# A change to a kernel

A Trainium2 kernel in raw Bass. Each change is traced through the code before it is run; then its result is given, and at the end why.

## The inputs

The reference program's inputs, by name, type and shape:

~~~text
x: float32 [50000, 128]
src: int32 [50000]
dst: int32 [50000]
edge_attr_70: float32 [50000, 70]
edge_weight: float32 [50000]
L0_gnn_W_self0: float32 [128, 128]
L0_gnn_W_neigh0: float32 [128, 128]
L0_gnn_b0: float32 [128]
L0_gnn_W_self1: float32 [128, 128]
L0_gnn_W_neigh1: float32 [128, 128]
L0_gnn_b1: float32 [128]
L1_gnn_Wf: float32 [449, 128]
L1_gnn_bf: float32 [128]
L1_gnn_Wq: float32 [128, 128]
L1_gnn_Wk: float32 [128, 128]
L1_gnn_Wa: float32 [128, 1]
L1_gnn_Wu: float32 [128, 128]
L1_gnn_bu: float32 [128]
L2_gnn_W: float32 [128, 128]
L2_gnn_b: float32 [128]
L2_gnn_bn_gamma: float32 [128]
L2_gnn_bn_beta: float32 [128]
L2_gnn_ln_gamma: float32 [128]
L2_gnn_ln_beta: float32 [128]
L3_gnn_W: float32 [3, 128, 128]
L3_gnn_b: float32 [3, 128]
~~~

## The kernel

This version passes the check below. Parts that the changes do not touch are left out, as marked.

~~~python
from contextlib import ExitStack
import concourse.bass as bass
from concourse import mybir
F32 = mybir.dt.float32
BF16 = mybir.dt.bfloat16
F16 = mybir.dt.float16
I32 = mybir.dt.int32
ALU = mybir.AluOpType
ACT = mybir.ActivationFunctionType
AX = mybir.AxisListType
P = 128
N_REAL = 50000
D = 128
TILES = 392
NP = TILES * P
STEPS = 2 * TILES
GT = 4
GROUPS = TILES // GT
RING = 7
SPARE = 16
HALF = 4
REGION = 8
# ... lines 23 to 28 stand in the diff
DEPTH = GT
AHEAD = 2
EPS = 1e-5
WARM = 16
CHUNKS = [(c * P, min(P, TILES - c * P)) for c in range((TILES + P - 1) // P)]
class Signal:
    def __init__(self, handle, base=WARM):
        self.sem, self.base = handle, base
    def at(self, n):
        return n + self.base
    def advance(self, n):
# ... lines 40 to 43 left out
    def mark(self, ins):
        ins.then_inc(self.counter.sem, 1)
        self.n += 1
        return self.counter.at(self.start + self.n)
    def wait(self, value=None):
        self.eng.wait_ge(self.counter.sem, self.counter.at(self.start + self.n) if value is None else value)
class Signals:
    def __init__(self, make):
# ... lines 52 to 66 left out
        self.out_ready = sig("out_ready")
# ... lines 68 to 71 left out
        self.part_ready = sig("part_ready")
# ... lines 73 to 77 left out
        self.k_ready = sig("k_ready")
        self.q_ready = sig("q_ready")
        self.prod_ready = sig("prod_ready")
        self.u_ready = sig("u_ready")
        self.um_ready = sig("um_ready")
        self.a_ready = sig("a_ready")
        self.g_ready = sig("g_ready")
        self.z_ready = sig("z_ready")
        self.first_add = sig("first_add")
        self.second_add = sig("second_add")
# ... lines 88 to 93 stand in the diff
    def sb(name, shape, dt=F32):
        return ctx.enter_context(nc.sbuf_tensor(name, shape, dt))
    def sig(name, base=WARM):
        return Signal(ctx.enter_context(nc.semaphore(name)), base)
    def dram(name, shape, dt=F32):
        return nc.dram_tensor(name, shape, dt, kind="Internal").ap()
    k.ps = ctx.enter_context(nc.psum_tensor("ps", [P, 8, 512], F32))
    k.ident = sb("ident", [P, P])
    k.iota = sb("iota", [P, P])
    k.w = {n: sb("w_" + n, [P, P]) for n in
# ... lines 104 to 113 left out
    k.rel = {o: sb("rel_" + o, [P, STEPS + SPT]) for o in ("dst", "src")}
    k.keep = {o: sb("keep_" + o, [P, STEPS + SPT]) for o in ("dst", "src")}
    k.weight = sb("weight_dst", [P, STEPS + SPT])
    k.idx = {o: sb("idx_" + o, [P, TILES + SLOTS], I32) for o in ("dst", "src")}
    k.edge_src = sb("edge_src", [P, TILES + SLOTS], I32)
    k.edge_dst = sb("edge_dst", [P, TILES + SLOTS], I32)
    k.ctl_slot = {o: sb("ctl_slot_" + o, [1, STEPS], I32) for o in ("dst", "src")}
    k.ctl_out = {o: sb("ctl_out_" + o, [1, 2, STEPS // 2], I32) for o in ("dst", "src")}
    k.ctl_ready = {o: sb("ctl_ready_" + o, [1, STEPS // REGION], I32) for o in ("dst", "src")}
    k.ctl_free = {o: sb("ctl_free_" + o, [1, GROUPS], I32) for o in ("dst", "src")}
    k.ctl_step = sb("ctl_step", [1, STEPS // REGION, 2, REGION], I32)
    k.ctl_need = sb("ctl_need", [1, STEPS // REGION, 5], I32)
    k.ctl_added = sb("ctl_added", [1, GROUPS], I32)
    k.ctl_last = sb("ctl_last", [1, GROUPS], I32)
# ... lines 128 to 131 left out
    k.table = [dram(f"table{n}", [NP, D]) for n in range(2)]
    k.agg = dram("agg", [NP + SPARE * P, D])
    k.agg_src = dram("agg_src", [NP + SPARE * P, ZW])
# ... lines 135 to 137 left out
    k.rec = {"dst": dram("rec_dst", [NP, 4]), "src": dram("rec_src", [NP, 2])}
# ... lines 139 to 152 left out
def constants_and_loads(k, ins):
# ... lines 154 to 170 left out
        to = k.b_row[name] if name in k.b_row else k.b[name][:, 0, :]
        loads.append((to[:, :], b.partition_broadcast(P)))
    sp_loads = loads[len(k.act_store):]
    first = k.sp_store + k.sp_dma + k.sp_second
    sp_signals = first + [k.sp_second[n % RING] for n in range(len(sp_loads) - len(first))]
    for signal in k.act_store + sp_signals:
        signal.advance(16)
    with ExitStack() as ctx:
        lane_i = ctx.enter_context(nc.sbuf_tensor("lane_i", [P, P], I32))
        diff_i = ctx.enter_context(nc.sbuf_tensor("diff_i", [P, P], I32))
# ... lines 181 to 183 left out
        def _(sp):
            for signal, (to, of) in zip(sp_signals, sp_loads):
                sp.dma_start(to, of).then_inc(signal.sem, 16)
            for signal in first:
# ... lines 188 to 195 left out
        def _(pool):
            pool.iota(lane_i[:, :], pattern=[[1, P]], base=0, channel_multiplier=0).then_inc(made, 1)
            pool.iota(diff_i[:, :], pattern=[[1, P]], base=0, channel_multiplier=-1).then_inc(made, 1)
            for n, signal in enumerate(k.pool_dma + k.pool_pair):
# ... lines 200 to 207 left out
        def _(dve):
            dve.wait_ge(made, 2)
            dve.tensor_copy(k.iota[:, :], lane_i[:, :])
            dve.tensor_scalar(k.ident[:, :], diff_i[:, :], 0.0, None, ALU.is_equal)
            dve.memset(k.eps[:, :], EPS)
            for signal in first + k.act_store:
# ... lines 214 to 219 left out
def prepare(k, ins):
    with ExitStack() as ctx:
        starts = {o: ctx.enter_context(k.nc.sbuf_tensor("starts_" + o, [P, TILES + 1], F32))
                  for o in ("src", "dst")}
        order_edges(k, ins, starts)
        for n, o in enumerate(("src", "dst")):
            plan_steps(k, n, o, starts[o])
def order_edges(k, ins, starts):
    nc, s = k.nc, k.s
    keys = ("src", "dst")
    with ExitStack() as ctx:
        def sb(name, shape, dt=F32):
            return ctx.enter_context(nc.sbuf_tensor(name, shape, dt))
        def sem(name):
# ... lines 234 to 241 stand in the diff
        ew_part = [sb(f"ew_part{n}", [P, TILES]) for n in range(3)]
        rest = [sb(f"ew_rest{n}", [P, TILES]) for n in range(2)]
        bins_i = sb("bins_i", [P, TILES + 1], I32)
        edge_i = sb("edge_i", [P, TILES], I32)
        bins = sb("bins", [P, TILES + 1], F16)
        lanes = sb("lanes", [P, P], F16)
        tri_i = sb("tri_i", [P, P], I32)
        before = sb("before", [P, P], BF16)
        from_on = sb("from_on", [P, P], BF16)
        onehot = sb("onehot_tile", [P, DEPTH, 2, TILES], BF16)
        lane_hot = sb("lane_hot", [P, DEPTH, 4, P], BF16)
        products = sb("products", [P, 2, GT, TILES], BF16)
        rec = {"dst": sb("recs_dst", [P, TILES, 4]), "src": sb("recs_src", [P, TILES, 2])}
        pos = sb("pos", [P, 2, 2, GT])
        pos_i = sb("pos_i", [P, 2, 2, GT], I32)
        pos_t = sb("pos_t", [P, 2, 2, GT], I32)
        pos_l = sb("pos_l", [P, 2, 2, GT], I32)
        place = sb("place", [P, 2, 2, GT], I32)
        staged = {"dst": sb("staged_dst", [P, 2, GT, 4]), "src": sb("staged_src", [P, 2, GT, 2])}
        iotas, loaded, prepared = sem("iotas"), sem("loaded"), sem("prepared")
        count_ps = {"src": k.ps[:, 0, 0:TILES + 1], "dst": k.ps[:, 1, 0:TILES + 1]}
        deg_ps = [k.ps[:, 2, 0:TILES], k.ps[:, 3, 0:TILES]]
        with nc.Block() as block:
            @block.sync
            def _(sp):
                sp.dma_start(k.edge_src[:, 0:TILES], ins["src"].rearrange("(p t) -> p t", p=P)).then_inc(loaded, 16)
                sp.dma_start(k.edge_dst[:, 0:TILES], ins["dst"].rearrange("(p t) -> p t", p=P)).then_inc(loaded, 16)
# ... lines 269 to 275 left out
            @block.vector
            def _(dve):
                c = Chain(k.dve_chain, dve)
                dve.wait_ge(iotas, 3)
                dve.tensor_copy(bins[:, :], bins_i[:, :])
                dve.tensor_copy(lanes[:, :], bins_i[:, 0:P])
                dve.tensor_scalar(before[:, :], tri_i[:, :], 0.0, None, ALU.is_gt)
                dve.tensor_scalar(from_on[:, :], tri_i[:, :], 0.0, None, ALU.is_le)
                dve.tensor_copy(rec["src"][:, :, 1], edge_i[:, :])
                dve.memset(rec["dst"][:, :, 3], 0.0)
                for o in keys:
# ... lines 287 to 296 stand in the diff
                c.wait()
                for o in keys:
# ... lines 299 to 305 stand in the diff
                c.wait()
                c.mark(dve.tensor_copy(part_b[:, :], rest[0][:, :]))
                c.wait()
                c.mark(dve.tensor_copy(ew_part[1][:, :], part_b[:, :]))
                c.wait()
                c.mark(dve.tensor_tensor(rest[1][:, :], rest[0][:, :], ew_part[1][:, :], ALU.subtract))
                c.wait()
                c.mark(dve.tensor_copy(part_b[:, :], rest[1][:, :]))
                c.wait()
                ins_ = c.mark(dve.tensor_copy(ew_part[2][:, :], part_b[:, :]))
# ... lines 316 to 318 left out
        tile_starts(k, keys, tile_i, bins, count_ps, starts)
        hot_ready, lane_ready, ranks_ready, weighted_ready = s.onehot_ready, s.part_ready, s.mm_done, s.w_ready
        ranked, counted = s.acc_done, s.step_done
        with nc.Block() as block:
            @block.vector
            def _(dve):
                per = 6
                def tile_hot(t, b, n, used):
                    if used:
                        dve.wait_ge(counted.sem, counted.at(t - (DEPTH - 1)))
                    dve.tensor_scalar(onehot[:, b, n, :], bins[:, 0:TILES], tile_f[keys[n]][:, bass.ds(t, 1)],
                                      None, ALU.is_equal).then_inc(hot_ready.sem, 1)
                def lanes_hot(t, b):
                    dve.tensor_scalar(lane_hot[:, b, 0, :], lanes[:, :], lane_f[:, bass.ds(t, 1)], None,
                                      ALU.is_equal).then_inc(lane_ready.sem, 1)
                def group(g, half, first):
                    c = Chain(k.dve_chain, dve, g, per)
                    for q in range(GT):
                        t = g * GT + q
                        ahead, b = t + AHEAD, (q + AHEAD) % DEPTH
                        if q == 0 and not first:
                            dve.wait_ge(k.pool_pair[half].sem, scattered(g, half))
                        for n, o in enumerate(keys):
                            dve.wait_ge(ranks_ready.sem, ranks_ready.at(t * 2 + n + 1))
                            dve.tensor_tensor_reduce(
                                products[:, n, q, :], onehot[:, q, n, :], count_ps[o][:, 0:TILES], 1.0, 0.0,
                                ALU.mult, ALU.add, pos[:, half, n, q:q + 1]).then_inc(ranked.sem, 1)
                        if q == GT - 1:
                            dve.wait_ge(ranked.sem, ranked.at((g + 1) * GT * 2))
                            c.mark(dve.tensor_copy(pos_i[:, half, :, :], pos[:, half, :, :]))
                            for o in keys:
                                c.mark(dve.tensor_copy(staged[o][:, half, :, :], rec[o][:, bass.ds(g * GT, GT), :]))
                        used = not first or q >= DEPTH - AHEAD
                        tile_hot(ahead, b, 0, used)
                        if q == GT - 1:
                            c.wait()
                            c.mark(dve.tensor_scalar(pos_t[:, half, :, :], pos_i[:, half, :, :], 7, None,
                                                     ALU.arith_shift_right))
                            c.mark(dve.tensor_scalar(pos_l[:, half, :, :], pos_i[:, half, :, :], 127, None,
                                                     ALU.bitwise_and))
# ... lines 359 to 361 left out
                    c.mark(dve.scalar_tensor_tensor(place[:, half, :, :], pos_l[:, half, :, :], float(TILES),
                                                    pos_t[:, half, :, :], ALU.mult, ALU.add))
# ... lines 364 to 372 left out
                with dve.Fori(1, GROUPS // 2) as it:
# ... lines 374 to 389 left out
            def _(act):
                with act.Fori(0, TILES // DEPTH) as it:
                    for b in range(DEPTH):
                        t = it * DEPTH + b
                        act.wait_ge(lane_ready.sem, lane_ready.at(t + 1))
                        for part in range(3):
                            act.activation(lane_hot[:, b, 1 + part, :], lane_hot[:, b, 0, :], ACT.Copy,
                                           scale=ew_part[part][:, bass.ds(t, 1)]).then_inc(weighted_ready.sem, 1)
# ... lines 398 to 401 left out
            def _(pe):
                def degrees(t, b, first):
                    for part in range(4):
# ... lines 405 to 408 left out
                        mm = pe.matmul(deg_ps[min(part, 1)], lane_hot[:, b, part, :], onehot[:, b, 1, :],
                                       start=first and part < 2, stop=True, skip_group_check=True)
                    mm.then_inc(counted.sem, 1)
                def tile(t, b, first):
                    for n, o in enumerate(keys):
                        if not (first and b == 0):
                            pe.wait_ge(ranked.sem, ranked.at(t * 2 + n - 1))
                            pe.matmul(count_ps[o][:, 0:TILES], from_on[:, :], onehot[:, (b - 1) % DEPTH, n, :],
                                      start=False, stop=True, skip_group_check=True)
                        pe.wait_ge(hot_ready.sem, hot_ready.at(t * 2 + n + 1))
                        pe.matmul(count_ps[o][:, 0:TILES], before[:, :], onehot[:, b, n, :], start=False,
                                  stop=True, skip_group_check=True).then_inc(ranks_ready.sem, 1)
                    if not (first and b == 0):
                        degrees(t - 1, (b - 1) % DEPTH, first and b == 1)
# ... lines 423 to 451 left out
def tile_starts(k, keys, tile_i, bins, count_ps, starts):
    nc, s = k.nc, k.s
    LOW = 16
    JOINT = 4
    HIGH = P // JOINT
    PARTS = 7
    cut = TILES // PARTS
    with ExitStack() as ctx:
        def sb(name, shape, dt=F32):
            return ctx.enter_context(nc.sbuf_tensor(name, shape, dt))
# ... lines 462 to 464 left out
        first_i, first = sb("first_i", [P, LOW], I32), sb("first_f", [P, LOW])
        counts = sb("counts", [P, 2, LOW])
        bins_f = sb("bins_f", [P, TILES + 1])
        after = sb("after", [P, 4, TILES + 1])
        ones = sb("ones_starts", [P, P])
        counted, tiles_made, starts_done = (ctx.enter_context(nc.semaphore(n)) for n in (
            "highs_lows_counted", "tiles_made", "starts_done"))
        with nc.Block() as block:
# ... lines 473 to 476 left out
            def _(dve):
# ... lines 478 to 503 left out
                for n in range(2):
                    dve.wait_ge(s.step_done.sem, s.step_done.at(2 * PARTS - 1 + n))
                    for block_ in range(JOINT):
                        lanes = slice(block_ * HIGH, (block_ + 1) * HIGH)
# ... lines 508 to 510 left out
                for n in range(2):
                    for l in range(LOW):
                        if n * LOW + l >= 4:
                            dve.wait_ge(s.mm_done.sem, s.mm_done.at(n * LOW + l - 3))
                        dve.tensor_scalar(after[:, l % 4, :], bins_f[:, :], first[:, l:l + 1],
                                          counts[:, n, l:l + 1], ALU.is_gt, ALU.mult
                                          ).then_inc(s.part_ready.sem, 1)
# ... lines 518 to 522 left out
            def _(pe):
                def count(part, first):
                    for n in range(2):
                        pe.wait_ge(s.onehot_ready.sem, s.onehot_ready.at(part * 2 + n + 1))
                        for m in range(0, cut, JOINT):
                            mm = pe.matmul(k.ps[:, 4 + n, 0:JOINT * LOW],
# ... lines 529 to 531 left out
                        mm.then_inc(s.step_done.sem, 1)
# ... lines 533 to 535 left out
                for n, o in enumerate(keys):
                    for l in range(LOW):
                        pe.wait_ge(s.part_ready.sem, s.part_ready.at(n * LOW + l + 1))
                        pe.matmul(count_ps[o], ones[:, :], after[:, l % 4, :], start=(l == 0), stop=True,
                                  skip_group_check=True).then_inc(s.mm_done.sem, 1)
# ... lines 541 to 544 left out
def plan_steps(k, number, o, starts):
    nc, s = k.nc, k.s
    with ExitStack() as ctx:
        def sb(name, shape, dt=F32):
            return ctx.enter_context(nc.sbuf_tensor(f"{name}_{o}", shape, dt))
        def sem(name):
            return ctx.enter_context(nc.semaphore(f"{name}_{o}"))
# ... lines 552 to 558 left out
        last = sb("last", [P, 2, 4])
# ... lines 560 to 565 left out
        ones = sb("ones_f", [P, P])
# ... lines 567 to 580 left out
        with nc.Block() as block:
            @block.sync
            def _(sp):
                sp.dma_start(recs[:, :, :], k.rec[o].rearrange("(p t) c -> p t c", p=P)).then_inc(loaded, 16)
                sp.wait_ge(last_ready, 1)
                for c in range(4):
                    sp.dma_start(k.last_step_dram[number, c * P:(c + 1) * P].rearrange("(p a) -> p a", a=1),
                                 last[:, 0, c:c + 1]).then_inc(last_out, 16)
# ... lines 589 to 730 left out
            def _(pe):
                pe.wait_ge(loaded, 16)
                for v, value in enumerate(values):
                    for n, (first, size) in enumerate(CHUNKS):
                        mm = pe.transpose(k.ps[0:size, v, n * P:(n + 1) * P], value[:, first:first + size],
                                          k.ident[:, :])
                    mm.then_inc(transposed, 1)
                pe.wait_ge(ready, 1)
                pe.wait_ge(copied, 1)
                for h in range(2):
                    cut = slice(h * half, (h + 1) * half)
                    jobs = [(2, ones, gt), (4, node_t, chosen)] + ([(6, w_t, chosen)] if o == "dst" else [])
                    for bank, lhs, rhs in jobs:
                        for n, (_, size) in enumerate(CHUNKS):
                            l = ones[0:size, :] if lhs is ones else lhs[0:size, n, :]
                            mm = pe.matmul(k.ps[:, bank + h, 0:half], l, rhs[0:size, n, cut],
                                           start=(n == 0), stop=(n == len(CHUNKS) - 1))
                mm.then_inc(summed, 1)
# ... lines 749 to 755 left out
def sum_over_nodes(k, o, table, width, out, weighted=False):
# ... lines 757 to 762 left out
    with ExitStack() as ctx:
        def sb(name, shape, dt=F32):
            return ctx.enter_context(nc.sbuf_tensor(k.name(name), shape, dt))
        ring = sb("ring", [P, SLOTS * width])
# ... lines 767 to 804 left out
        def _(dve):
# ... lines 806 to 814 left out
            with dve.Fori(0, turns) as it:
# ... lines 816 to 819 left out
                for half in range(SPT // HALF):
# ... lines 821 to 826 left out
                    for n in range(HALF):
# ... lines 828 to 831 left out
                        dve.scalar_tensor_tensor(acc[:, q, 0:cols], acc[:, (q - 1) % SPT, 0:cols],
                                                 keep[:, q:q + 1], k.ps[:, q % 8, 0:cols],
                                                 ALU.mult, ALU.add).then_inc(s.acc_done.sem, 1)
# ... lines 835 to 871 left out
        def _(act):
            def stage_columns(step, region):
# ... lines 874 to 877 left out
                act.copy(keep[:, cut], k.keep[o][:, bass.ds(step, REGION)]).then_inc(s.cols_staged.sem, 1)
# ... lines 879 to 918 left out
def fold_layers(k):
    nc = k.nc
    with ExitStack() as ctx:
        def sb(name, shape):
            return ctx.enter_context(nc.sbuf_tensor(name, shape, F32))
        turned = sb("turned", [P, 4, P])
        two = sb("w_two", [P, P])
        turns_done, turns_copied, two_done, two_copied, rows_done, rows_copied = (
            ctx.enter_context(nc.semaphore(n)) for n in
            ("turns_done", "turns_copied", "two_done", "two_copied", "rows_done", "rows_copied"))
        with nc.Block() as block:
            @block.tensor
            def _(pe):
                for n, m in enumerate((k.w["g0"], k.w["g1"], k.b_row["g0"], k.b_row["g1"])):
                    mm = pe.transpose(k.ps[:, 0, n * P:(n + 1) * P], m[:, :], k.ident[:, :])
                mm.then_inc(turns_done, 1)
# ... lines 935 to 953 left out
def graph_pass(k, table, out, out_scale, row=None, tiles=None, weighted=False):
# ... lines 955 to 957 left out
    UNROLL = 2 * RING
    LEAD = 5
    BLOCK = GT * D
# ... lines 961 to 965 left out
    with ExitStack() as ctx:
        def sb(name, shape, dt=F32):
            return ctx.enter_context(nc.sbuf_tensor(k.name(name), shape, dt))
        ring = sb("ring", [P, (SLOTS + 1) * D])
# ... lines 970 to 972 left out
        addend, total = (sb(n, [P, (RING + 1) * BLOCK]) for n in ("addend", "total")) if adds_to else (None, sums)
# ... lines 974 to 1009 left out
        def _(dve):
# ... lines 1011 to 1015 left out
            with dve.Fori(0, STEPS // HOTS) as it:
# ... lines 1017 to 1019 left out
                for region in range(2):
                    need = nc.values_load_multi_w_load_instructions(
                        k.ctl_need[0:1, bass.ds(it * 2 + region, 1), :].rearrange("a m c -> a (m c)"),
                        engines=[dve.engine], min_val=0, max_val=RING * BLOCK,
                        skip_runtime_bounds_check_because="worked out by plan_steps, waits are masked below")[1]
                    dve.wait_ge(s.tiles_ready.sem, s.tiles_ready.at(need[0] & 1023))
                    for half in range(2):
# ... lines 1027 to 1045 left out
                        dve.tensor_tensor(total[:, at], sums[:, at], addend[:, at], ALU.add).then_inc(added.sem, 1)
# ... lines 1047 to 1051 left out
        def _(pe):
            for b in range(8):
                mm = pe.matmul(k.ps[:, b, 0:D], k.ident[:, :], k.ident[:, :], start=True, stop=True,
                               skip_group_check=True)
            mm.then_inc(opened, 1)
            flat = k.ps.rearrange("p b d -> p (b d)")
            with pe.Fori(0, STEPS // HOTS) as it:
                hots = pe.snap(it * (HOTS // HALF) + s.onehot_ready.base)
                for region in range(2):
# ... lines 1061 to 1065 left out
                    for q in range(REGION):
                        if q % HALF == 0:
                            pe.wait_ge(s.onehot_ready.sem, hots + (region * 2 + q // HALF + 1))
                        pe.matmul(flat[:, bass.ds(banks[q], D)], hot[:, region * REGION + q, :],
                                  ring[:, bass.ds(slots[q], D)], start=False, stop=True,
                                  skip_group_check=True).then_inc(s.step_done.sem, 1)
        @block.scalar
        def _(act):
# ... lines 1074 to 1078 left out
            def begin(lap, n):
                r = n % RING
                act.wait_ge(k.sp_dma[r].sem, k.sp_dma[r].at((lap * 2 + n // RING + 1) * (16 * loads)))
                first = (n % 2) * GT
                act.copy(k.ps[:, first:first + GT, 0:D], seed[:, r]).then_inc(seeded.sem, 1)
            def end(lap, n):
                full = act.value_load(k.ctl_last[0:1, bass.ds(lap * UNROLL + n, 1)], min_val=0, max_val=STEPS)
                act.wait_ge(s.step_done.sem, s.step_done.at(full))
# ... lines 1087 to 1098 left out
            def turn(lap, n, more):
                end(lap, n)
                if more > 1:
                    begin(lap, n + 2)
                if more and row is not None:
                    constants(lap, n + 1)
            with act.Fori(0, laps - 1) as lap:
                for n in range(UNROLL):
                    turn(lap, n, 2)
            for n in range(UNROLL):
                turn(laps - 1, n, UNROLL - 1 - n)
        @block.sync
        def _(sp):
            def load(lap, n):
# ... lines 1113 to 1116 left out
                sp.dma_start(seed[:, r], rows(table, at, GT)).then_inc(k.sp_dma[r].sem, 16)
                if tiles is not None:
                    sp.dma_start(block_of(addend, r), rows(tiles, at, GT)).then_inc(k.sp_dma[r].sem, 16)
            def store(lap, n):
                r = n % RING
                if adds_to:
                    turns = sp.value_load(k.ctl_added[0:1, bass.ds(lap * UNROLL + n, 1)], min_val=1, max_val=STEPS)
# ... lines 1124 to 1127 left out
                sp.dma_start(rows(out, (lap * UNROLL + n) * GT, GT), block_of(total, r)
# ... lines 1129 to 1131 left out
            with sp.Fori(0, laps - 1) as lap:
# ... lines 1133 to 1153 left out
class Turn:
    def __init__(self, loop, g, r, it, n):
        self.loop, self.g, self.r, self.it, self.n = loop, g, r, it, n
    @property
    def b(self):
        return self.r % 2
    @property
    def done(self):
        return self.loop.count(self.n + 1)
    @property
    def prior(self):
        return self.loop.count(self.n)
    @property
    def free(self):
        return self.loop.count(self.n if self.r == 0 else self.n - 1)
    @property
    def slot_before(self):
        return self.loop.count(self.n + 1 - RING)
    def landed(self, dmas):
        return self.loop.rounds(self.loop.k.sp_dma[self.r].base, dmas, (self.n - self.r) // RING + 1)
    def gathered(self, dmas):
        return self.loop.rounds(self.loop.k.pool_dma[self.r].base, dmas, (self.n - self.r) // RING + 1)
    def rounds_of(self, signals, dmas):
        return self.loop.rounds(signals[self.r].base, dmas, (self.n - self.r) // RING)
    def stored(self, dmas):
        return self.loop.rounds(self.loop.k.pool_dma[self.r].base, dmas, (self.n - self.r) // RING)
class Round:
    def __init__(self, k, eng, it):
        self.k, self.eng, self.it, self.known = k, eng, it, {}
    def value(self, key, make):
        if isinstance(self.it, int):
            return make()
        if key not in self.known:
            self.known[key] = self.eng.snap(make())
        return self.known[key]
    def count(self, n):
        first = self.value("first", lambda: self.it * RING + self.k.top)
        return first if n == 0 else self.value(n, lambda: first + n)
    def rounds(self, base, dmas, more):
        return self.value((base, dmas, more), lambda: (self.it + more) * (16 * dmas) + base)
def by_groups(k, eng, *parts):
    def turn(loop, r, ends):
        for lag, part in parts:
            n = r - lag
            if not ends or 0 <= loop.it * RING + n < GROUPS:
                part(Turn(loop, loop.it * RING + n, n % RING, loop.it + n // RING, n))
    first = Round(k, eng, 0)
    for r in range(RING):
        turn(first, r, True)
    with eng.Fori(1, GROUPS // RING) as it:
        loop = Round(k, eng, it)
        for r in range(RING):
            turn(loop, r, False)
    end = Round(k, eng, GROUPS // RING)
    for r in range(max(lag for lag, _ in parts)):
        turn(end, r, True)
def node_pass(k, loads, stores, engines, tallies, used_up=()):
    nc, s = k.nc, k.s
    counted = k.s.all + [signal for pair in k.norm_signals for signal in pair]
    k.top = max(signal.base for signal in counted)
    with nc.Block() as block:
        @block.sync
        def _(sp):
            def body(t):
                for signal in used_up:
                    sp.wait_ge(signal.sem, t.slot_before)
                if not used_up:
                    sp.wait_ge(k.pool_dma[t.r].sem, t.stored(len(stores)))
# ... lines 1222 to 1228 stand in the diff
        def _(pool):
            level(k, pool, counted)
            def body(t):
                pool.wait_ge(s.out_ready.sem, t.done)
                pool.sem_inc(k.pool_pass, 1)
                for buf, table in stores:
                    pool.dma_start(rows(table, t.g * GT, GT), buf[:, t.r]).then_inc(k.pool_dma[t.r].sem, 16)
            if "gpsimd" in engines:
                by_groups(k, pool, (0, lambda t: engines["gpsimd"](pool, t)), (4, body))
            else:
# ... lines 1239 to 1250 left out
class Norm:
    def __init__(self, k, ctx, number=0):
        self.k = k
        self.bn, self.stat, self.root_sig, self.inverse, self.scaled, self.factor = (x[number] for x in k.norm_signals)
        def sb(name, shape):
            return ctx.enter_context(k.nc.sbuf_tensor(k.name(name), shape, F32))
# ... lines 1257 to 1279 left out
    def scale_by(self, dve, t, extra):
        dve.wait_ge(self.inverse.sem, t.done)
        dve.tensor_tensor(self.scale[:, t.r, :], self.scale[:, t.r, :], extra, ALU.mult
                          ).then_inc(self.scaled.sem, 1)
    def row_shift(self, dve, t, scaled):
        dve.wait_ge((self.scaled if scaled else self.inverse).sem, t.done)
        dve.scalar_tensor_tensor(self.shift[:, t.r, :], self.mv[:, t.r, :, 0], -1.0, self.scale[:, t.r, :],
                                 ALU.mult, ALU.mult).then_inc(self.factor.sem, 1)
# ... lines 1288 to 1301 left out
def ring_buffer(k, ctx, name, width=D):
    return ctx.enter_context(k.nc.sbuf_tensor(k.name(name), [P, RING, GT, width], F32))
def pair_buffer(k, ctx, name):
    return ctx.enter_context(k.nc.sbuf_tensor(k.name(name), [P, 2, GT, D], F32))
def bank(k, n):
    return k.ps[:, n, :].rearrange("p (t d) -> p t d", t=GT)
def norm_pass(k, x, out):
    s = k.s
    with ExitStack() as ctx:
# ... lines 1311 to 1318 left out
        def scalar(act):
            def apply(t):
                act.wait_ge(k.pool_dma[t.r].sem, t.stored(1))
                norm.apply(act, t, hb, xb, ACT.Relu).then_inc(s.out_ready.sem, 1)
            by_groups(k, act, (1, lambda t: norm.square_root(act, t)), (3, apply))
        node_pass(k, [(xb, x)], [(hb, out)], {"vector": vector, "scalar": scalar},
                  [(s.out_ready, 1)] + norm.tallies(), (s.out_ready,))
def sage_pass(k, h, w_self, w_neigh, bias, out, x=None, x_out=None):
    s = k.s
    with ExitStack() as ctx:
        hb, ab = ring_buffer(k, ctx, "h"), ring_buffer(k, ctx, "agg")
# ... lines 1330 to 1334 left out
        loads = [(hb, h), (ab, k.agg)] + ([(xb, x)] if x is not None else [])
# ... lines 1336 to 1338 left out
        def scalar(act):
            def means(t):
# ... lines 1341 to 1343 left out
                for q in range(GT):
                    ins = act.activation(mean[:, b, q, :], ab[:, t.r, q, :], ACT.Copy,
                                         scale=k.mean_scale[:, bass.ds(t.g * GT + q, 1)])
                ins.then_inc(s.part_ready.sem, 1)
# ... lines 1348 to 1352 left out
            def relu(t):
                act.wait_ge(s.mm_read.sem, t.done)
                act.activation(ob[:, t.r], yb[:, t.r], ACT.Relu).then_inc(s.out_ready.sem, 1)
            def normed(t):
                norm.apply(act, t, ob, yb, ACT.Relu).then_inc(s.out_ready.sem, 1)
# ... lines 1358 to 1361 left out
        def tensor(pe):
            def turn(t):
                b = t.b
                landed(pe, t)
                pe.wait_ge(s.in_copied.sem, t.free)
                for q in range(GT):
                    mm = pe.transpose(bank(k, b)[:, q, :], hb[:, t.r, q, :], k.ident[:, :])
                mm.then_inc(s.in_t.sem, 1)
                pe.wait_ge(s.part_ready.sem, t.done)
                pe.wait_ge(s.h_copied.sem, t.free)
                for q in range(GT):
                    mm = pe.transpose(bank(k, 2 + b)[:, q, :], mean[:, b, q, :], k.ident[:, :])
                mm.then_inc(s.h_t.sem, 1)
            def multiply(t):
# ... lines 1376 to 1379 left out
                for q in range(GT):
                    pe.matmul(bank(k, 4 + b)[:, q, :], h_t[:, b, q, :], w_self[:, :], start=True, stop=False)
                    mm = pe.matmul(bank(k, 4 + b)[:, q, :], a_t[:, b, q, :], w_neigh[:, :],
                                   start=False, stop=True)
                mm.then_inc(s.mm_done.sem, 1)
# ... lines 1385 to 1408 left out
        node_pass(k, loads, stores, {"vector": vector, "scalar": scalar, "tensor": tensor},
                  [(s.out_ready, 1), (s.h_t, 1), (s.part_ready, 1), (s.in_t, 1),
                   (s.mm_done, 1), (s.in_copied, 1), (s.h_copied, 1), (s.mm_read, 1)]
                  + (norm.tallies() + [(s.x_ready, 1)] if x is not None else []),
                  (s.in_t, s.part_ready) + ((s.x_ready,) if x is not None else ()))
def attention_pass(k, h, x, x_out, out):
    s = k.s
    with ExitStack() as ctx:
        hb, ab = ring_buffer(k, ctx, "h"), ring_buffer(k, ctx, "agg", ZW)
# ... lines 1418 to 1421 left out
        loads = [(hb, h), (ab, k.agg_src, ZW), (xb, x)]
        def landed(eng, t):
            eng.wait_ge(k.sp_dma[t.r].sem, t.landed(len(loads)))
        def scalar(act):
            def first(t):
# ... lines 1427 to 1432 left out
            def stored(t):
                act.wait_ge(s.mm2_done.sem, t.done)
                act.copy(ob[:, t.r], bank(k, 6 + t.b)).then_inc(s.out_ready.sem, 1)
            by_groups(k, act, (2, lambda t: norm.square_root(act, t)), (0, first), (6, stored), (3, normed))
        def tensor(pe):
            def turn(t):
                b = t.b
                landed(pe, t)
                pe.wait_ge(s.in_copied.sem, t.free)
                for q in range(GT):
                    mm = pe.transpose(bank(k, b)[:, q, :], hb[:, t.r, q, :], k.ident[:, :])
                mm.then_inc(s.in_t.sem, 1)
            def multiply(t):
# ... lines 1446 to 1448 left out
                for q in range(GT):
                    mm = pe.matmul(bank(k, 4 + b)[:, q, :], h_t[:, b, q, :], k.w["u"][:, :],
                                   start=True, stop=True)
                mm.then_inc(s.mm_done.sem, 1)
            def turn_normed(t):
# ... lines 1454 to 1456 left out
                for q in range(GT):
                    mm = pe.transpose(bank(k, 2 + b)[:, q, :], nb[:, t.r, q, :], k.ident[:, :])
                mm.then_inc(s.h_t.sem, 1)
            def multiply_normed(t):
                b = t.b
                pe.wait_ge(s.h_copied.sem, t.done)
                pe.wait_ge(s.out_ready.sem, t.free)
                for q in range(GT):
                    mm = pe.matmul(bank(k, 6 + b)[:, q, :], n_t[:, b, q, :], k.w["gcn"][:, :],
                                   start=True, stop=True)
                mm.then_inc(s.mm2_done.sem, 1)
            by_groups(k, pe, (1, multiply), (4, turn_normed), (0, turn), (5, multiply_normed))
        def vector(dve):
            def weigh(t):
                landed(dve, t)
                for q in range(GT):
                    ins = dve.scalar_tensor_tensor(xb[:, t.r, q, :], ab[:, t.r, q, 0:D], ab[:, t.r, q, D + 1:D + 2],
                                                   xb[:, t.r, q, :], ALU.mult, ALU.add)
# ... lines 1475 to 1480 left out
            def total(t):
                dve.wait_ge(s.mm_read.sem, t.done)
                dve.wait_ge(s.second_add.sem, t.done)
                dve.tensor_tensor(yb[:, t.r], yb[:, t.r], xb[:, t.r], ALU.add).then_inc(s.x_ready.sem, 1)
# ... lines 1485 to 1487 left out
            def scale(t):
                norm.scale_by(dve, t, k.dinv_w[:, bass.ds(t.g * GT, GT)])
# ... lines 1490 to 1494 left out
            by_groups(k, dve, (3, lambda t: norm.inverse_root(dve, t)), (1, bias), (3, scale), (0, weigh),
                      (3, lambda t: norm.row_shift(dve, t, True)), (1, total), (4, copy), (1, moments),
                      (1, lambda t: norm.mean_variance(dve, t)))
        node_pass(k, loads, [(ob, out), (yb, x_out)], {"vector": vector, "scalar": scalar, "tensor": tensor},
                  [(s.out_ready, 1), (s.h_t, 1), (s.in_t, 1), (s.mm_done, 1), (s.in_copied, 1),
                   (s.h_copied, 1), (s.mm_read, 1), (s.x_ready, 1), (s.h_ready, 1),
                   (s.mm2_done, 1), (s.second_add, 1)] + norm.tallies(extra=True), (s.h_t, s.x_ready))
def elu_pass(k, x, out):
    s, nc = k.s, k.nc
    with ExitStack() as ctx:
        ab, tb = ring_buffer(k, ctx, "x"), ring_buffer(k, ctx, "y")
        eb, qb = ring_buffer(k, ctx, "exp"), ring_buffer(k, ctx, "square")
        ones = ctx.enter_context(nc.sbuf_tensor("ones_col", [P, 1], F32))
        ones_ready = ctx.enter_context(nc.semaphore("ones_col_ready"))
        def vector(dve):
            dve.memset(ones[:, :], 1.0).then_inc(ones_ready, 1)
# ... lines 1511 to 1513 left out
            def less_one(t):
                dve.wait_ge(s.exp_ready.sem, t.done)
                dve.tensor_scalar(eb[:, t.r], eb[:, t.r], 1.0, -1.0, ALU.min, ALU.add).then_inc(s.second_add.sem, 1)
            def larger(t):
                dve.wait_ge(s.second_add.sem, t.done)
                dve.tensor_tensor(eb[:, t.r], eb[:, t.r], tb[:, t.r], ALU.max).then_inc(s.h_ready.sem, 1)
            by_groups(k, dve, (2, less_one), (0, biased), (2, larger))
        def scalar(act):
            def exponential(t):
                act.wait_ge(s.x_ready.sem, t.done)
                act.wait_ge(k.pool_dma[t.r].sem, t.stored(1))
                act.activation(eb[:, t.r], tb[:, t.r], ACT.Exp).then_inc(s.exp_ready.sem, 1)
            def square(t):
                act.wait_ge(s.h_ready.sem, t.done)
                act.activation(qb[:, t.r], eb[:, t.r], ACT.Square).then_inc(s.part_ready.sem, 1)
# ... lines 1529 to 1559 stand in the diff
                   (s.h_ready, 1), (s.part_ready, 1)], (s.h_ready,))
def batch_factors(k):
    nc = k.nc
    with ExitStack() as ctx:
        def sb(name, shape):
            return ctx.enter_context(nc.sbuf_tensor(name, shape, F32))
        means, sq = sb("bn_means", [1, 2, D]), sb("bn_sq", [1, D])
        factor = sb("bn_factor", [1, 2, D])
        ones = sb("ones_row", [1, P])
        var_ready, root_ready, rows_ready, spread = (ctx.enter_context(nc.semaphore(n)) for n in (
            "var_ready", "root_ready_bn", "rows_ready", "spread"))
        with nc.Block() as block:
            @block.vector
            def _(dve):
                c = Chain(k.dve_chain, dve)
                dve.memset(ones[:, :], 1.0)
# ... lines 1576 to 1579 left out
                c.mark(dve.tensor_scalar(means[:, :, :], means[:, :, :], 1.0 / N_REAL, None, ALU.mult))
                c.wait()
                c.mark(dve.tensor_tensor(sq[:, :], means[:, 0, :], means[:, 0, :], ALU.mult))
# ... lines 1583 to 1589 left out
                c.mark(dve.tensor_tensor(factor[:, 0, :], sq[:, :], k.bn_rows[:, 0, :], ALU.mult))
                c.wait()
                c.mark(dve.tensor_tensor(sq[:, :], means[:, 0, :], factor[:, 0, :], ALU.mult))
# ... lines 1593 to 1596 left out
                for n, name in enumerate(("bn_a", "bn_b")):
# ... lines 1598 to 1605 left out
            def _(pe):
                pe.wait_ge(rows_ready, 1)
                pe.matmul(k.ps[:, 2, 0:2 * D], ones[:, :], factor[:, :, :].rearrange("p n d -> p (n d)"),
                          start=True, stop=True).then_inc(spread, 1)
def batch_pass(k, o, x, x_out, out):
# ... lines 1611 to 1614 left out
    with ExitStack() as ctx:
        eb, xb, yb, ob, zb, tb = (ring_buffer(k, ctx, n) for n in ("o", "x", "y", "out", "z", "table"))
# ... lines 1617 to 1621 left out
        def _(sp):
            def load(t):
# ... lines 1624 to 1626 left out
                for buf, of in ((eb, o), (xb, x)):
                    sp.dma_start(buf[:, t.r], rows(of, t.g * GT, GT)).then_inc(k.sp_dma[t.r].sem, 16)
            by_groups(k, sp, (0, load))
        @block.gpsimd
        def _(pool):
            level(k, pool, counted)
            def enter(t):
                pool.wait_ge(k.sp_dma[t.r].sem, t.landed(2))
                pool.sem_inc(k.pool_pass, 1)
                pool.tensor_tensor(eb[:, t.r], eb[:, t.r], k.b["bn_a"][:, :, :], ALU.mult).then_inc(s.first_add.sem, 1)
# ... lines 1637 to 1642 left out
            def store(t):
                pool.wait_ge(s.out_ready.sem, t.done)
                pool.wait_ge(s.z_ready.sem, t.done)
                pool.sem_inc(k.pool_pass, 1)
                for buf, to in stores:
                    pool.dma_start(rows(to, t.g * GT, GT), buf[:, t.r]).then_inc(k.pool_dma[t.r].sem, 16)
# ... lines 1649 to 1652 left out
        def _(dve):
            def shift(t):
                dve.wait_ge(s.first_add.sem, t.done)
                dve.tensor_tensor(eb[:, t.r], eb[:, t.r], k.b["bn_b"][:, :, :], ALU.add).then_inc(s.second_add.sem, 1)
            def inner_moments(t):
                dve.wait_ge(s.second_add.sem, t.done)
                inner.moments(dve, eb, t)
            def gamma(t):
                dve.wait_ge(s.h_ready.sem, t.done)
                dve.tensor_tensor(yb[:, t.r], yb[:, t.r], k.b["ln_g"][:, :, :], ALU.mult).then_inc(s.f_ready.sem, 1)
# ... lines 1663 to 1669 left out
            by_groups(k, dve, (2, gamma), (1, lambda t: inner.inverse_root(dve, t)),
                      (3, lambda t: outer.inverse_root(dve, t)), (0, shift),
                      (1, lambda t: inner.row_shift(dve, t, False)),
                      (3, lambda t: outer.scale_by(dve, t, k.dinv_c[:, bass.ds(t.g * GT, GT)])),
# ... lines 1674 to 1677 left out
        def _(pe):
            def turn(t):
                pe.wait_ge(s.q_ready.sem, t.done)
                pe.wait_ge(s.in_copied.sem, t.free)
                for q in range(GT):
                    mm = pe.transpose(bank(k, t.b)[:, q, :], ob[:, t.r, q, :], k.ident[:, :])
                mm.then_inc(s.in_t.sem, 1)
            def multiply(t):
                pe.wait_ge(s.in_copied.sem, t.done)
                pe.wait_ge(s.out_ready.sem, t.free)
                for q in range(GT):
                    mm = pe.matmul(bank(k, 4 + t.b)[:, q, :], o_t[:, t.b, q, :], k.g_all[:, :],
                                   start=True, stop=True)
                mm.then_inc(s.mm_done.sem, 1)
            by_groups(k, pe, (5, multiply), (4, turn))
        @block.scalar
        def _(act):
            def inner_norm(t):
                act.wait_ge(s.q_ready.sem, t.slot_before)
                act.wait_ge(s.z_ready.sem, t.slot_before)
                inner.apply(act, t, yb, eb, ACT.Identity).then_inc(s.h_ready.sem, 1)
# ... lines 1699 to 1705 left out
            def product(t):
                act.wait_ge(s.mm_done.sem, t.done)
                act.wait_ge(k.pool_dma[t.r].sem, t.stored(2))
                act.copy(tb[:, t.r], bank(k, 4 + t.b)).then_inc(s.out_ready.sem, 1)
# ... lines 1710 to 1719 left out
def edge_pass(k, h, ins):
# ... lines 1721 to 1727 left out
    with ExitStack() as ctx:
        def sb(name, shape, dt=F32):
            return ctx.enter_context(nc.sbuf_tensor(name, shape, dt))
# ... lines 1731 to 1739 left out
        B_NI, B_NJ, B_EA, B_PRE, B_Q, B_K, B_U, B_G = range(8)
        ps = k.ps
        with nc.Block() as block:
# ... lines 1743 to 1770 left out
            def _(sp):
                def load(t):
                    sp.wait_ge(k.sp_second[t.r].sem, t.rounds_of(k.sp_second, 1))
                    sp.sem_inc(k.sp_pass, 1)
                    sp.dma_start(ea[:, t.r], ea_in[:, bass.ds(t.g * GT, GT), :]).then_inc(k.sp_dma[t.r].sem, 16)
# ... lines 1776 to 1784 left out
            def _(pe):
                def turn(t):
                    pe.wait_ge(k.pool_dma[t.r].sem, t.gathered(2 * GT))
                    pe.wait_ge(k.sp_dma[t.r].sem, t.landed(1))
                    pe.wait_ge(s.in_copied.sem, t.prior)
                    pe.wait_ge(s.nj_copied.sem, t.prior)
                    pe.wait_ge(s.ea_copied.sem, t.prior)
                    for q in range(GT):
                        cut = slice(q * P, (q + 1) * P)
                        pe.transpose(ps[:, B_NI, cut], ni[:, t.r, cut], k.ident[:, :])
                        pe.transpose(ps[:, B_NJ, cut], nj[:, t.r, cut], k.ident[:, :])
                        mm = pe.transpose(ps[0:EF, B_EA, cut], ea[:, t.r, q, 0:EF], k.ident[:, :])
                    mm.then_inc(s.in_t.sem, 1)
# ... lines 1798 to 1814 left out
                def score(t):
                    pe.wait_ge(s.prod_ready.sem, t.done)
                    pe.wait_ge(s.um_ready.sem, t.prior)
                    for q in range(GT):
                        mm = pe.matmul(ps[:, B_U, q:q + 1], prod[:, t.b, q * P:(q + 1) * P], k.wa[:, :],
                                       start=True, stop=True)
                    mm.then_inc(s.u_ready.sem, 1)
                    pe.wait_ge(s.z_ready.sem, t.prior)
                    for q in range(GT):
                        cut = slice(q * P, (q + 1) * P)
                        mm = pe.matmul(ps[:, B_G, cut], f_t[:, t.r, cut], k.w["u"][:, :], start=True, stop=True)
                    mm.then_inc(s.g_ready.sem, 1)
# ... lines 1827 to 1951 left out
~~~

## The check

Each version is built for the chip and then run in the instruction-level simulator with its race detector on. The run must end, and the outputs must be finite and agree with the reference within bounds. A version can fail by a data race, a semaphore race, a deadlock, NaN or inf, wrong values, a read of memory that it has not written, or a refusal by the build. The simulator fills memory that was never written with NaN and refuses most reads of bytes that still belong to an earlier tile.

## Change 1, to the kernel above

~~~diff
--- before.py
+++ after.py
@@ -23,6 +23,7 @@
 SPT = 16
 SLOTS = RING * GT
 LANDING = 2
+REAL_GROUPS = (N_REAL - (P - 1) * TILES) // GT
 EA = 70
 EF = 65
 ZW = 130
@@ -88,6 +89,8 @@
 class Program:
     pass
 def rows(ap, first, tiles):
+    return ap.rearrange("(p t) d -> p t d", p=P)[:, bass.ds(first, tiles), :]
+def tile_rows(ap, first, tiles):
     return ap[bass.ds(first * P, tiles * P), :].rearrange("(t p) d -> p t d", p=P)
 def setup(k, ctx):
     nc = k.nc
@@ -234,8 +237,9 @@
             return ctx.enter_context(nc.semaphore(name))
         node_i = {"src": k.edge_src, "dst": k.edge_dst}
         tile_i = {o: sb(f"tile_i_{o}", [P, TILES], I32) for o in keys}
+        lane_of = {o: sb(f"lane_of_{o}", [P, TILES], I32) for o in keys}
+        place_of = {o: sb(f"place_of_{o}", [P, TILES], I32) for o in keys}
         tile_f = {o: sb(f"tile_f_{o}", [P, TILES + AHEAD]) for o in keys}
-        lane_i = sb("lane_dst_i", [P, TILES], I32)
         lane_f = sb("lane_dst_f", [P, TILES + AHEAD])
         ew = sb("ew", [P, TILES])
         part_b = sb("part_b", [P, TILES], BF16)
@@ -287,10 +291,25 @@
                     dve.memset(node_i[o][:, TILES:], 0)
                 dve.wait_ge(loaded, 48)
                 for o in keys:
-                    dve.tensor_scalar(tile_i[o][:, :], node_i[o][:, 0:TILES], 7, None, ALU.arith_shift_right)
-                dve.tensor_scalar(lane_i[:, :], node_i["dst"][:, 0:TILES], 127, None, ALU.bitwise_and)
-                dve.tensor_copy(rec["src"][:, :, 0], node_i["src"][:, 0:TILES])
-                dve.tensor_copy(rec["dst"][:, :, 0], node_i["dst"][:, 0:TILES])
+                    c.mark(dve.tensor_scalar(lane_of[o][:, :], node_i[o][:, 0:TILES], 3, None, ALU.arith_shift_right))
+                c.wait()
+                for o in keys:
+                    c.mark(dve.tensor_scalar(lane_of[o][:, :], lane_of[o][:, :], float(-(-65536 // (TILES // 8))), None,
+                                             ALU.mult))
+                c.wait()
+                for o in keys:
+                    c.mark(dve.tensor_scalar(lane_of[o][:, :], lane_of[o][:, :], 16, None, ALU.arith_shift_right))
+                c.wait()
+                for o in keys:
+                    c.mark(dve.scalar_tensor_tensor(tile_i[o][:, :], lane_of[o][:, :], -float(TILES),
+                                                    node_i[o][:, 0:TILES], ALU.mult, ALU.add))
+                c.wait()
+                for o in keys:
+                    c.mark(dve.scalar_tensor_tensor(place_of[o][:, :], tile_i[o][:, :], float(P), lane_of[o][:, :],
+                                                    ALU.mult, ALU.add))
+                c.wait()
+                for o in keys:
+                    dve.tensor_copy(rec[o][:, :, 0], place_of[o][:, :])
                 dve.tensor_copy(rec["dst"][:, :, 1], node_i["src"][:, 0:TILES])
                 c.mark(dve.tensor_copy(rec["dst"][:, :, 2], ew[:, :]))
                 c.mark(dve.tensor_copy(part_b[:, :], ew[:, :]))
@@ -299,7 +318,7 @@
                     dve.memset(tile_f[o][:, TILES:], -1.0)
                     dve.tensor_copy(tile_f[o][:, 0:TILES], tile_i[o][:, :])
                 dve.memset(lane_f[:, TILES:], -1.0)
-                dve.tensor_copy(lane_f[:, 0:TILES], lane_i[:, :])
+                dve.tensor_copy(lane_f[:, 0:TILES], lane_of["dst"][:, :])
                 c.mark(dve.tensor_copy(ew_part[0][:, :], part_b[:, :]))
                 c.wait()
                 c.mark(dve.tensor_tensor(rest[0][:, :], ew[:, :], ew_part[0][:, :], ALU.subtract))
@@ -1222,7 +1241,8 @@
                 sp.sem_inc(k.sp_pass, 1)
                 for buf, table, *cols in loads:
                     c = cols[0] if cols else D
-                    sp.dma_start(buf[:, t.r, :, 0:c], rows(table, t.g * GT, GT)[:, :, 0:c]
+                    by = tile_rows if table in (k.agg, k.agg_src) else rows
+                    sp.dma_start(buf[:, t.r, :, 0:c], by(table, t.g * GT, GT)[:, :, 0:c]
                                  ).then_inc(k.sp_dma[t.r].sem, 16)
             by_groups(k, sp, (0, body))
         @block.gpsimd
@@ -1529,31 +1549,26 @@
             by_groups(k, act, (1, exponential), (3, square))
         def tensor(pe):
             pe.wait_ge(ones_ready, 1)
-            def total(t):
+            def total(t, lanes):
                 pe.wait_ge(s.part_ready.sem, t.done)
                 first = isinstance(t.g, int) and t.g == 0
                 for n, buf in enumerate((eb, qb)):
-                    mm = pe.matmul(k.ps[0:1, n, :], ones[:, :], buf[:, t.r].rearrange("p t d -> p (t d)"),
+                    mm = pe.matmul(k.ps[0:1, n, :], ones[0:lanes, :], buf[0:lanes, t.r].rearrange("p t d -> p (t d)"),
                                    start=first, stop=True, skip_group_check=True)
                 mm.then_inc(s.out_ready.sem, 1)
-            def tail(t):
-                pe.wait_ge(s.part_ready.sem, t.done)
-                for n, buf in enumerate((eb, qb)):
-                    for q in range(GT):
-                        real = min(P, N_REAL - (t.g * GT + q) * P)
-                        if real > 0:
-                            mm = pe.matmul(k.ps[0:1, n, q * P:(q + 1) * P], ones[0:real, :], buf[0:real, t.r, q, :],
-                                           start=False, stop=True, skip_group_check=True)
-                mm.then_inc(s.out_ready.sem, 1)
-            for r in range(RING):
-                total(Turn(Round(k, pe, 0), r, r, 0, r))
-            with pe.Fori(1, GROUPS // RING - 1) as it:
+            full, short = REAL_GROUPS // RING, -(-REAL_GROUPS // RING)
+            def turn(it, lanes):
                 loop = Round(k, pe, it)
                 for r in range(RING):
-                    total(Turn(loop, it * RING + r, r, it, r))
-            for r in range(RING):
-                last = Turn(Round(k, pe, GROUPS // RING - 1), GROUPS - RING + r, r, GROUPS // RING - 1, r)
-                (tail if r == RING - 1 else total)(last)
+                    t = Turn(loop, it * RING + r, r, it, r)
+                    total(t, lanes if lanes else P if t.g < REAL_GROUPS else P - 1)
+            turn(0, P)
+            with pe.Fori(1, full) as it:
+                turn(it, P)
+            for it in range(full, short):
+                turn(it, None)
+            with pe.Fori(short, GROUPS // RING) as it:
+                turn(it, P - 1)
         node_pass(k, [(ab, x)], [(eb, out)],
                   {"vector": vector, "scalar": scalar, "tensor": tensor},
                   [(s.out_ready, 1), (s.second_add, 1), (s.x_ready, 1), (s.exp_ready, 1),
~~~

### Trace

1. The hunks, in order.
 - Header: `REAL_GROUPS = (N_REAL - (P - 1) * TILES) // GT` is added.
 - `rows` now views a DRAM table as `(p t) d`; the old view lives on as `tile_rows`.
 - `order_edges`: `lane_i` goes; int32 `lane_of` and `place_of` [P, 392] arrive for both keys.
 - The DVE block: shift/and becomes shift by 3, multiply, shift by 16, then two fused steps. `rec[o][:, :, 0]` takes `place_of`.
 - `lane_f` reads `lane_of["dst"]`.
 - `node_pass` loads use `tile_rows` only for `k.agg` and `k.agg_src`.
 - `elu_pass` PE: `tail` goes, lane counts P or P-1 come, and the loops are split at `full` and `short`. PSUM banks 0 and 1 and `part_ready`/`out_ready` are touched.

2. Layout of `rows`. Node n sits at row n, so partition n // 392, tile n % 392. The slice for group g is 4 consecutive rows per partition, 512 floats contiguous. Shape [128, 4, 128] equals that of `buf[:, t.r]`. `agg` has NP + 16*128 rows in tile order, and a `(p t)` split of it would move the lanes; `tile_rows` keeps it. This closes for the node passes. `graph_pass` also uses `rows` for `table` and `out`, and some of its row and store lines are left out, so its out target cannot be checked wholly.

3. Does `elu_pass` count only real nodes? 127 * 392 = 49784, and 50000 - 49784 = 216 real tiles on lane 127. REAL_GROUPS = 54. full = 54 // 7 = 7, short = 8. Turn 0 uses P; Fori covers 1 to 6 with P; it = 7 covers groups 49 to 55: 49 to 53 with P, 54 and 55 with 127; Fori 8 to 13 covers 56 to 97 with 127. GROUPS = 98 = 14 * 7. Inside Fori `lanes` is truthy, so `t.g < REAL_GROUPS` is never evaluated on a register. Each group waits for `part_ready` at `t.done` and increments `out_ready` once, 98 in all as before. `start=first` is true only for g = 0 on both banks; later matmuls accumulate on the columns whose bits that start set. `ones[0:127, :]` and `buf[0:127, ...]` both start at partition 0. The removed tail took its own wait along, and `total` has the same one. Closed.

4. Are the new DVE steps ordered? Each of the shift, multiply, shift, fused and place pairs is marked on the chain and followed by `c.wait()` before its reader, so the Trainium skill's stale same-engine read (VectorE, the DRAIN section) cannot occur. The copy to `rec[o]` follows a wait as well. `tile_f` and `lane_f` are read from `tile_i` and `lane_of` after the later `c.wait()`. No race stands here.

5. Space: `place_of` two and `lane_of` two against one `lane_i` adds 3 * 1568 = 4704 bytes per partition. The total cannot be formed from the printed lines.

6. Is the division exact? TILES // 8 = 49. 65536 // 49 = 1337 with remainder 23, so the constant is 1338. The largest m = n >> 3 of a real node is 49999 >> 3 = 6249, product 8361162, below 2^24, so fp32 holds it exactly. The result sought is n // 392 = m // 49. But 1338 * 49 = 65562, an excess of 26 over 65536. With m = 49q + r, the computed value is floor(q + (r + 26m/65536)/49). It is right only while r + 26m/65536 < 49. For r = 48 that needs m < 2520.6.

7. First failing value: m = 49 * 51 + 48 = 2547. 2547 * 1338 = 3407886, and 52 * 65536 = 3407872, so the shift gives 52, where 51 is right. Nodes 20376 to 20383 get lane 52. Then `tile_i` = 20376 - 52 * 392 = -8, up to -1. An early value, m = 48: 64224 >> 16 = 0, correct. At the far end, r = 47 also fails once 26m/65536 reaches 2, from m = 5042. About 76 lanes lose eight nodes each and about 24 of them eight more, some 800 nodes of 50000.

8. What follows for an edge at such a node? `tile_f` is -8, and `bins`, built from an iota of TILES + 1 entries, would hold no such bin. The one-hot row is all zero, so the edge is counted in no tile and `tensor_tensor_reduce` gives pos = 0. Its `place` becomes 0 * 392 + 0 = 0, on the printed formula (lines 364 to 372 are left out). The record goes to row 0 of `k.rec[o]` with the others of its kind. The sort needs NP edges on NP distinct rows. With uniformly spread nodes about 2 percent of 50176 edges, some 980 per key (the 176 padding edges at node 50175 among them), never get a row of their own, and as many rows at the end of the order stay unwritten.

9. Who reads those rows? `sp.dma_start(recs[:, :, :], k.rec[o]...)` in `plan_steps` reads the whole table. Row (pos % 128) * 392 + pos // 128 places the missing tail in the last eight or so columns across the partitions. No printed line writes `k.rec` otherwise. That memory is NaN from the fill, and record fields feed `rel`, `weight` and `idx`. A NaN weight or lane entering a one-hot matmul gives NaN for the tile. Even if some of it were masked, the missing edges alone would make the aggregates wrong. Repeated writes to row 0 by separate scatters may also be seen as a race, but whether those are ordered is in left-out lines.

10. Weighing. The reciprocal 1338 is too coarse for m above 2520; this is arithmetic, met on every schedule. The lost records leave unwritten rows that `plan_steps` loads. The forecast is NaN from those rows, with plain wrong values or a refused unwritten read as next likely forms; a race over row 0 is only possible.

Verdict before the run: it produces NaN or inf (chance of passing: 4 in 100).

### Result

The version failed with a data race.

~~~text
RaceCondition: Single-core race (core 0)
WRITE(rec_src) without proper synchronization with prior op WRITE(rec_src) that updates pool_pair0 to 32, but this WRITE only waited on pool_pair0 >= 16. Both are SDMA packets (numbered per (queue, engine) ring, over the whole run, in the order their producers registered them): prior is packet #9 on SWDGE queue 0 (qPoolDynamic) engine 1; current is packets on SWDGE queue 0 (qPoolDynamic) engines 2,8,10 (#10 on engine 0): one is a single packet on engine 1 and the other is sprayed over several engines, of which that one is not known to move, alone, the bytes both touch, so no ring position is c [cut]
Prior Instruction I-1360 :  PL DMACopy out=[dt.float32@rec_src_set:[[2, 50176], [1, 2]]] in=[dt.float32@staged_src_set:[[16, 128], [1, 2]], dt.int32@place_set:[[16, 128], [1, 1]], R[Pool_last_index_1358]] queue=qPoolDynamic mode=Copy oob_is_err=True cce_op=AluOpType.bypass single_packet=False ant_dge_precooked=False  update:S[pool_pair0]+=16
Current Instruction I-1363 :  PL DMACopy out=[dt.float32@rec_src_set:[[2, 50176], [1, 2]]] in=[dt.float32@staged_src_set+2:[[16, 128], [1, 2]], dt.int32@place_set+1:[[16, 128], [1, 1]], R[Pool_last_index_1361]] queue=qPoolDynamic mode=Copy oob_is_err=True cce_op=AluOpType.bypass single_packet=False ant_dge_precooked=False  update:S[pool_pair0]+=16
~~~

## Trying a fix

Steps 6 to 8 found it: 1338 with shift 16 misplaces nodes, and their edges share row 0. I-1360 and I-1363 write `rec_src` from staging slots 0 and 1; the second waits only for `pool_pair0` >= 16, not 32. Distinct rows require an exact quotient. The message is cut.

~~~diff
--- before.py
+++ after.py
@@ -295,9 +295,9 @@
                 c.wait()
                 for o in keys:
-                    c.mark(dve.tensor_scalar(lane_of[o][:, :], lane_of[o][:, :], float(-(-65536 // (TILES // 8))), None,
+                    c.mark(dve.tensor_scalar(lane_of[o][:, :], lane_of[o][:, :], float(-(-131072 // (TILES // 8))), None,
                                              ALU.mult))
                 c.wait()
                 for o in keys:
-                    c.mark(dve.tensor_scalar(lane_of[o][:, :], lane_of[o][:, :], 16, None, ALU.arith_shift_right))
+                    c.mark(dve.tensor_scalar(lane_of[o][:, :], lane_of[o][:, :], 17, None, ALU.arith_shift_right))
                 c.wait()
                 for o in keys:
~~~

The constant becomes 2675, with 2675 * 49 = 131075, an excess of 3. Even for m = 6271, the last padded node's, 3m = 18813 stays below 131072, so every quotient is exact. The product 16774925 stays below 2^24. Every edge then has a valid tile and its own row. No space, wait or count changes. What remains is a layout mismatch at a left-out caller of `rows`, notably the `tiles` argument of `graph_pass`, which would give wrong values. Chance of passing: 84 in 100.

The patched version passed the check.

The run confirms the reciprocal: with 2675 and a shift by 17 the check passes; it was not run on a chip. The patch cures the fault and adds no wait, gives up no part of the change, and no printed line repeats the slip. That the edges "share row 0" rests partly on left-out lines, so it is only likely. The risk seen in `tiles` of `graph_pass` did not show.

## Why change 1 failed

The scatters of one group may stay unordered among themselves only while their places differ. That rule comes from the sort: each edge has its own rank, and so its own row of `k.rec[o]`. Before the change, shift by 7 and mask by 127 were exact for every node, so every edge fell in a real bin.

A chip would be harmed: by the Trainium skill's DMA page a row repeated within one scatter keeps one writer's data, and only a wait on the first DMA's completion semaphore orders the writes of two DMAs; as many rows at the end of the order as there are lost edges stay unwritten.

The trace in hindsight. Steps 6 to 8 reached the root cause. Step 10 misranked its consequences: "a race over row 0 is only possible". Step 9 had put the ordering of the scatters down to left-out lines and stopped there.

Program order decides what is met first. The scatters of `order_edges` run before `plan_steps` loads `k.rec[o]`, so NaN from unwritten rows can only come later. The printed wait `dve.wait_ge(k.pool_pair[half].sem, scattered(g, half))` stands once per group, at q == 0 and only where `first` is false, and guards reuse of the buffers, not one scatter against the next. At 1.6 percent of the nodes, a tile of 128 edges holds about two bad ones if nodes are spread evenly, so a clash in the first group was near certain.

Step 7's "about 24" is 25: q runs from 102 to 126 for r = 47. The unwritten rows of step 9 would follow from the same fault, and the patched version no longer has it.

To carry over. When a change replaces shift and mask by a reciprocal multiply, check the error bound with the largest input and the largest remainder together (trying the last real node alone can mislead: m = 6249 has remainder 26 and came out right even with 1338); if the result places scatter rows, duplicate rows can make unordered scatters race before any later reader sees the damage.
